# A change to a kernel

A Trainium2 kernel in raw Bass. Each change is traced through the code before it is run; then its result is given, and at the end why.

## The inputs

From the reference program:

~~~python
kernel_name = 'mk_recurrent_d2_jaxref_r8_b607f4'
~~~

The reference program's inputs, by name, type and shape:

~~~text
L0_attn_x: float32 [8, 512, 128]
L0_attn_w_qkv: float32 [128, 384]
L0_attn_b_qkv: float32 [384]
L0_attn_w_proj: float32 [128, 128]
L0_attn_b_proj: float32 [128]
L0_ffn_router_w: float32 [128, 8]
L0_ffn_w1: float32 [8, 128, 352]
L0_ffn_v1: float32 [8, 128, 352]
L0_ffn_w2: float32 [8, 352, 128]
L0_ffn_bias: float32 [128]
L1_attn_Wq: float32 [128, 128]
L1_attn_Wk: float32 [128, 128]
L1_attn_Wv: float32 [128, 128]
L1_attn_Wc: float32 [128, 128]
L1_attn_Ltri: float32 [16, 8, 8]
L1_ffn_Wr: float32 [128, 8]
L1_ffn_br: float32 [8]
L1_ffn_Wi: float32 [8, 128, 512]
L1_ffn_bi: float32 [8, 512]
L1_ffn_Wg: float32 [8, 128, 512]
L1_ffn_bg: float32 [8, 512]
L1_ffn_Wo: float32 [8, 512, 128]
L1_ffn_bo: float32 [8, 128]
L1_ffn_gamma: float32 [8, 128]
L1_ffn_beta: float32 [8, 128]
~~~

## The kernel

This version passes the check below. Parts that the changes do not touch are left out, as marked.

~~~python
from contextlib import ExitStack
import concourse.bass as bass
from concourse import mybir
F32 = mybir.dt.float32
F32R = mybir.dt.float32r
BF16 = mybir.dt.bfloat16
I32 = mybir.dt.int32
U32 = mybir.dt.uint32
ALU = mybir.AluOpType
ACT = mybir.ActivationFunctionType
AX = mybir.AxisListType.X
P = 128
EXPERTS = 8
SEQS = 8
SEQ = 512
QT = SEQ // P
TOK_TILES = SEQS * QT
HEADS = 16
HD = 8
GROUPS = 4
TILE = 512
TILES = 24
CHOICES = 2 * TOK_TILES
EPS_LN = 1e-5
EPS_EXPERT = 1e-12
def build(nc, x, w_qkv, b_qkv, w_proj, b_proj, router_w, w1, v1, w2, ffn_bias,
          Wq, Wk, Wv, Wc, Ltri, Wr, br, Wi, bi, Wg, bg, Wo, bo, gamma, beta, out):
    D = x.shape[2]
    F0 = w1.shape[2]
    F1 = Wi.shape[2]
    SCALE = float(HD) ** -0.5
    CH = [[(0, 128), (128, 128), (256, F0 - 256)], [(c * 128, 128) for c in range(F1 // 128)]]
    FMAX = F1
    DX = D + 1
    slots_x = [nc.dram_tensor(f"slots_x{L}", [TILES * TILE, DX], F32, kind="Internal").ap() for L in range(2)]
    TOKENS, TOKEN_ROW = SEQS * SEQ, TILES * TILE
    token_y = nc.dram_tensor("token_y", [TOKEN_ROW + 2 * TOKENS, D], F32, kind="Internal").ap()
    ctx = ExitStack()
    with ctx:
        def sb(name, shape, dt=F32):
            return ctx.enter_context(nc.sbuf_tensor(name, shape, dt))
        def sem(name):
            return ctx.enter_context(nc.semaphore(name))
        ps = ctx.enter_context(nc.psum_tensor("ps", [P, 8, 512], F32))
        with nc.sbuf_tensor("Km01", [P, 2, 4, SEQ], F32R) as Km01:
# ... lines 46 to 52 left out
        before = sb("before", [P, P], BF16)
# ... lines 54 to 64 left out
        LOQ, LOK, BQ, BK, BV, NROWS = 0, 1, 2, 6, 10, 11
# ... lines 66 to 132 left out
        def stage():
            space = ExitStack()
            count = [0]
            def take(*shape, dt=F32):
                count[0] += 1
                return space.enter_context(nc.sbuf_tensor(f"stage{len(stages)}_{count[0]}", [P, *shape], dt)
                                           )[tuple([slice(None)] * (1 + len(shape)))]
            stages.append(space)
            return take, lambda *shape: take(*shape, dt=F32R)
        stages = []
        take, take_r = stage()
        NZ = TILES * TILE // P
# ... lines 145 to 156 left out
        vT = take(SEQ)
        o_sb = take(SEQ)
        onorm = take(QT, D)
        onT = take(SEQ)
# ... lines 161 to 218 left out
        h_set, down_mm, y_read = two("h_set"), two("down_mm"), two("y_read")
        xb_set, y_set = sem("xb_set"), two("y_set")
        est_chain, evar_set, erstd_set, xhat_set = (
            sem("est_chain"), sem("evar_set"), sem("erstd_set"), sem("xhat_set"))
# ... lines 223 to 231 left out
        k_in, km_zero = sem("k_in"), sem("km_zero")
        st_mm, exp_set, pv_mm, o_read, oT_mm, onorm_set = (
            sem("st_mm"), sem("exp_set"), sem("pv_mm"), sem("o_read"), sem("oT_mm"), sem("onorm_set"))
        rden_set = sem("rden_set")
        vT_mm, vT_set, vtp_mm, vaug_set = sem("vT_mm"), sem("vT_set"), sem("vtp_mm"), sem("vaug_set")
# ... lines 237 to 244 left out
        def spread(ap, axis, shape):
            return ap.unsqueeze(axis).to_broadcast(shape)
        def seq_of(tile, b):
            return tile[:, b, :] if isinstance(b, int) else tile[:, bass.ds(b, 1), :].rearrange("p a n -> p (a n)")
        def rows_of(tile, b):
            return tile[:, b * QT:(b + 1) * QT, :] if isinstance(b, int) else tile[:, bass.ds(b * QT, QT), :]
        def split3(pe, out_ap, w_hi_ap, w_lo_ap, x_hi_ap, x_lo_ap, start=True, stop=True):
            pe.matmul(out_ap, w_hi_ap, x_hi_ap, start=start, stop=False)
            pe.matmul(out_ap, w_hi_ap, x_lo_ap, start=False, stop=False)
            return pe.matmul(out_ap, w_lo_ap, x_hi_ap, start=False, stop=stop)
        def steps(eng, step):
            class Now:
                def __init__(self, u):
                    self.main, self.tail = 0 <= u < 32, 1 <= u <= 32
                    self.max, self.proj, self.low = 0 <= u + 2 < 32, 0 <= u + 3 < 32, 0 <= u + 1 < 32
                    self.first = u < 1
# ... lines 261 to 267 left out
        def chunk_steps(eng, step):
            for m in range(-4, 2):
                step(m, m, 0, lambda n, m=m: 0 <= m + n < TOK_TILES)
            with eng.Fori(0, TOK_TILES // 8 - 1) as k:
                for s in range(2, 10):
                    step(k * 8 + s, s, k, lambda n: True)
            for m in range(26, TOK_TILES + 2):
                step(m, m, 0, lambda n, m=m: 0 <= m + n < TOK_TILES)
        def chunk_of(s, k):
            return k * 2 + (s // 8 * 2 + s % 2), s % 8 // 2
        N_A, N_B = 8, 7
        NDN = [2, 2]
        block = ctx.enter_context(nc.Block())
        @block.sync
        def _(sp):
# ... lines 283 to 300 left out
            def max_rows(u, r, g):
                sp.wait_ge(mhi_set, u + 1)
                sp.wait_ge(mlo_set, u + 1)
                for row, src in ((24, m_hi), (25, m_lo)):
                    dst = Qs[row:P:32, g, :].bitcast(F32)
                    sp.dma_start(dst, src[:, r, :].bitcast(F32)).then_inc(m_in, 16)
            def mask_keys(w, g):
                sp.wait_ge(stack_set, w * 2 + 1)
                for j in range(4):
                    h = slice(32 * j, 32 * j + 32)
                    sp.dma_start(Km[g][h, j, :].bitcast(F32), Ks[h, g % 2, :].bitcast(F32)).then_inc(k_in, 16)
            def attend(u, g, b, now):
                if now.low:
                    max_rows(u + 1, (g + 1) % 2, (g + 1) % GROUPS)
                if now.proj:
                    mask_keys(u + 3, (g + 3) % GROUPS)
            sp.wait_ge(km_zero, 1)
            steps(sp, attend)
            def expert_loads(L):
                nch = len(CH[L])
                F = (F0, F1)[L]
                gate, up, down = ((w1, v1, w2), (Wi, Wg, Wo))[L]
                def expert_of(i):
                    return sp.value_load(eid[0:1, bass.ds(i, 1)], min_val=0, max_val=EXPERTS - 1)
                def load_up(i, r, e=None):
                    e = expert_of(i) if e is None else e
                    for n, w in enumerate((gate, up)):
                        sp.dma_start(wraw[:, r, n * F:(n + 1) * F],
                                     w[bass.ds(e, 1), :, :].rearrange("a p n -> (a p) n")).then_inc(up_in[L][r], 16)
                def load_x(i, r):
                    sp.dma_start(xg[:, r, :, :].rearrange("p k d -> p (k d)"),
                                 slots_x[L][bass.ds(i * TILE, TILE), :].rearrange("(p k) d -> p (k d)", p=P)
                                 ).then_inc(xg_in[L][r], 16)
                def load_down(i, r, e=None):
                    e = expert_of(i) if e is None else e
                    wd = down[bass.ds(e, 1), :, :].rearrange("a f n -> (a f) n")
                    if L == 0:
                        sp.dma_start(wdn[:, r, 0:2, :],
                                     wd[0:2 * P, :].rearrange("(c p) n -> p c n", p=P)).then_inc(dn_in[L][r], 16)
                        sp.dma_start(wdn[0:F - 2 * P, r, 2, :], wd[2 * P:F, :]).then_inc(dn_in[L][r], 16)
                    else:
                        sp.dma_start(wdn[:, r, :, :],
                                     wd.rearrange("(c p) n -> p c n", p=P)).then_inc(dn_in[L][r], 16)
                        sp.dma_start(ebcol[:, r, :],
                                     ebias[:, bass.ds(e, 1), :].rearrange("p a n -> p (a n)")).then_inc(dn_in[L][r], 16)
                def load_vecs(i, r, e=None):
                    e = expert_of(i) if e is None else e
                    for n, w in enumerate((bo, gamma, beta)):
                        sp.dma_start(vecs[:, r, n, :],
                                     w[bass.ds(e, 1), :].to_broadcast([P, D])).then_inc(vec_in[r], 16)
                sp.wait_ge(pos_set[L], 2)
                sp.wait_ge(scattered[L], 16 * CHOICES)
                sp.wait_ge((attn_set, attn1_set)[L], (SEQS + 1, TOK_TILES)[L])
                for i in range(2):
                    load_up(i, i)
                    load_x(i, i)
                    load_down(i, i)
                    if L == 1:
                        load_vecs(i, i)
                sp.wait_ge(w_lo_set[L], 1)
                load_up(2, 0)
                def refill(i, r, down=True, up=True, later=True):
                    e0 = expert_of(i) if L == 1 and later else None
                    e1 = expert_of(i + 1) if down else None
                    e3 = expert_of(i + 3) if up else None
                    if down:
                        sp.wait_ge(down_mm[L], i * nch)
                        load_down(i + 1, 1 - r, e1)
                    if L == 1 and later:
                        sp.wait_ge(y_set[1], i - 1)
                        load_vecs(i, r, e0)
                    if up:
                        sp.wait_ge(w_lo_set[L], i + 2)
                        load_up(i + 3, 1 - r, e3)
                    sp.wait_ge(gT_mm[L], i + 1)
                    sp.wait_ge(ids_set[L], i + 1)
                    if L == 1:
                        sp.wait_ge(xb_set, i + 1)
                    load_x(i + 2, r)
                refill(0, 0, down=False, later=False)
                refill(1, 1, later=False)
                with sp.Fori(1, (TILES - 2) // 2 - 1) as k:
                    refill(k * 2, 0)
                    refill(k * 2 + 1, 1)
                refill(TILES - 4, 0)
                refill(TILES - 3, 1, up=False)
                sp.wait_ge(down_mm[L], (TILES - 2) * nch)
                load_down(TILES - 1, 1)
                if L == 1:
                    for i in (TILES - 2, TILES - 1):
                        sp.wait_ge(y_set[1], i - 1)
                        load_vecs(i, i % 2)
            sp.wait_ge(attn_set, SEQS + 1)
            sp.dma_start(xres[:, :, :], x.rearrange("s (t p) d -> p (s t) d", p=P)).then_inc(ld_x_again, 16)
            def load_outputs(L):
                sp.wait_ge(y_stored[L], 64 * TILES)
                for b in range(SEQS):
                    if b >= 2:
                        sp.wait_ge(z_ready[L], b - 1)
                    for n in range(2):
                        at = TOKEN_ROW + n * TOKENS + b * SEQ
                        sp.dma_start(yg[:, b % 2, n, :, :],
                                     token_y[at:at + SEQ, :].rearrange("(t p) d -> p t d", p=P)
                                     ).then_inc(gathered[L][b % 2], 16)
                    if L == 1 and b >= 2:
                        store_out(b - 2)
            def store_out(b):
                sp.wait_ge(x_set[1], b + 1)
                sp.dma_start(out[b, :, :].rearrange("(t p) d -> p t d", p=P),
                             xres[:, QT * b:QT * (b + 1), :]).then_inc(stored, 16)
            expert_loads(0)
            load_outputs(0)
            def load_chunk(m, s, k, now):
                if now(4):
                    if now(0):
                        sp.wait_ge(qkv_mm, m + 1)
                    b, c = chunk_of(s + 4, k)
                    for n, src in enumerate((xT_hi, xT_lo)):
                        sp.dma_start(xs[:, s % 4, n, :].bitcast(F32),
                                     seq_of(src, b)[:, c * P:(c + 1) * P].bitcast(F32)).then_inc(xs_in[s % 4], 16)
            sp.wait_ge(pos_set[1], 2)
            sp.wait_ge(xlo_set[1], SEQS)
            chunk_steps(sp, load_chunk)
            expert_loads(1)
            load_outputs(1)
            store_out(SEQS - 2)
            store_out(SEQS - 1)
            sp.wait_ge(stored, 16 * SEQS)
        @block.gpsimd
        def _(pool):
            def fill(ap, value):
                pool.memset(ap, value).then_inc(pool_mem, 1)
            for n in (1, 2):
                pool.memset(zeros[:, n * (NZ // 3):(n + 1) * (NZ // 3), :], 0.0).then_inc(zero_set, 1)
            pool.wait_ge(zero_set, 3)
# ... lines 436 to 447 left out
            def keep(ap, pattern, base, mult, op=ALU.is_ge, fill_with=0.0):
                pool.affine_select(out=ap, in_=ap, compare_op=op, fill=fill_with, base=base,
                                   pattern=pattern, channel_multiplier=mult).then_inc(pool_con, 1)
# ... lines 451 to 467 left out
            def outer(m):
                pool.wait_ge(qkv_set, m + 1)
                if m >= 2:
                    pool.wait_ge(kv_lo_set, m - 1)
                four = [P, HEADS, HD, HD]
                by_head = qkv[:, m % 4, :, :].rearrange("p n (h r) -> p n h r", r=HD)
                pool.tensor_tensor(kv[:, m % 2, :, :, :], spread(by_head[:, 1, :, :], 2, four),
                                   spread(by_head[:, 2, :, :], 3, four), ALU.mult).then_inc(kv_set, 1)
            def norm_and_scatter(L):
# ... lines 477 to 480 left out
                if L == 0:
                    pool.wait_ge(slots_zero, 32)
                else:
                    for m in (0, 1):
                        outer(m)
                for n in range(2):
# ... lines 487 to 493 left out
                    for t in range(TOK_TILES):
# ... lines 495 to 498 left out
                        pool.indirect_dma_start(
                            out=slots_x[L], out_offset=bass.IndirectOffsetOnAxis(ap=pos[:, c:c + 1], axis=0),
                            in_=xn[:, t, :], in_offset=None).then_inc(scattered[L], 16)
            def experts(L):
                NW = 2 * (F0, F1)[L]
                nch = len(CH[L])
                def low_weights(i, r):
                    pool.wait_ge(w_hi_set[L], i + 1)
                    pool.tensor_tensor(wu_lo[:, r, 0:NW], wraw[:, r, 0:NW],
                                       wu_hi[:, r, 0:NW].bitcast(F32), ALU.subtract).then_inc(w_lo_set[L], 1)
                def add_bias(i, r, k):
                    pool.wait_ge(vec_in[r], (k + 1) * 48)
                    pool.wait_ge(xg_in[L][r], (k + 1) * 16)
                    if not (isinstance(i, int) and i < 2):
                        pool.wait_ge(y_read[L], i - 1)
                    pool.tensor_tensor(xb[:, r, :, :], xg[:, r, :, 0:D],
                                       spread(vecs[:, r, 0, :], 1, [P, 4, D]), ALU.add).then_inc(xb_set, 1)
                def root(i, r):
                    pool.wait_ge(evar_set, i + 1)
                    pool.tensor_tensor(everstd[:, r, :], everstd[:, r, :], half[:, 0:4], ALU.pow
                                       ).then_inc(erstd_set, 1)
                def rows_of_tile(i, r, stored):
                    pool.wait_ge(ids_set[L], i + 1)
                    if not (isinstance(i, int) and i < 2):
                        pool.wait_ge(y_stored[L], stored * 64)
                    pool.tensor_copy(ids_now[:, r, :], ids[:, i, :] if isinstance(i, int) else
                                     ids[:, bass.ds(i, 1), :].rearrange("p a q -> p (a q)")).then_inc(ids_now_set[L], 1)
                def scatter(i, r):
                    pool.wait_ge(ids_now_set[L], i + 1)
                    pool.wait_ge((y_read[0], y_set[1])[L], i + 1)
                    pool.sem_inc(rows_go[L], 1)
                    for q in range(4):
                        pool.indirect_dma_start(
                            out=token_y, out_offset=bass.IndirectOffsetOnAxis(ap=ids_now[:, r, q:q + 1], axis=0),
                            in_=ysb[:, r, q, :], in_offset=None).then_inc(y_stored[L], 16)
                low_weights(0, 0)
                low_weights(1, 1)
                if L == 0:
                    def rows(i, r):
                        rows_of_tile(i, r, i)
                        scatter(i, r)
# ... lines 540 to 549 left out
                def tile(i, r, k, more=True):
                    if more:
                        low_weights(i + 1, 1 - r)
                    rows_of_tile(i - 1, 1 - r, i - 2)
                    add_bias(i, r, k)
                    root(i - 1, 1 - r)
                    if not (isinstance(i, int) and i < 2):
                        scatter(i - 2, r)
# ... lines 558 to 563 left out
                tile(TILES - 2, 0, TILES // 2 - 1)
                tile(TILES - 1, 1, TILES // 2 - 1, more=False)
                rows_of_tile(TILES - 1, 1, TILES - 2)
                root(TILES - 1, 1)
# ... lines 568 to 574 left out
        def _(pe):
# ... lines 576 to 587 left out
            def combine_weights():
                pe.wait_ge(setup_ev, 1)
                pe.matmul(ps[:, 4, P:2 * P], ldiagT[:, :], ldiagT[:, :], start=True, stop=True).then_inc(pe_setup, 1)
                pe.wait_ge(setup_ev, 2)
                pe.matmul(ps[:, 4, 2 * P:3 * P], bdiag[:, :], w4T[:, 3, :], start=True, stop=True
                          ).then_inc(pe_setup, 1)
            def norm(L):
                def router(b):
                    pe.wait_ge(xhi_set[L], b + 1)
                    pe.wait_ge(xlo_set[L], b + 1)
                    for t in range(QT):
                        at = (b * QT + t) * EXPERTS
                        tok = slice(t * P, (t + 1) * P)
                        for n, (half_x, half_w) in enumerate(((xT_hi, wr_hi), (xT_hi, wr_lo), (xT_lo, wr_hi))):
                            mm = pe.matmul(ps[:, 2, at:at + EXPERTS], half_x[:, b, tok], half_w[:, L, :],
                                           start=(n == 0), stop=(n == 2))
                    mm.then_inc(logit_mm[L], 1)
# ... lines 605 to 615 left out
            def routing(L):
# ... lines 617 to 624 left out
                pe.matmul(ps[:, 5, :], before[:, :], hot_b[:, :, :, :].rearrange("p t k e -> p (t k e)"),
                          start=True, stop=False)
                pe.matmul(ps[:, 5, :], ones64[:, :], carry[:, :, :].rearrange("p c e -> p (c e)"),
                          start=False, stop=True).then_inc(pos_mm[L], 1)
            def attend(u, g, b, now):
                v, w = u + 2, u + 3
                bw = b if g == 0 else b + 1
                for t in range(4):
                    if t == 0 and now.main:
# ... lines 634 to 637 left out
                    for j in range(4):
# ... lines 639 to 645 left out
                        if now.max:
                            if not (isinstance(v, int) and v * 16 + i < 2):
                                pe.wait_ge(max_set, v * 16 + (i - 1))
                            g2 = (g + 2) % GROUPS
                            pe.matmul(ps[:, i % 2, :], Qs[:, g2, t * P:(t + 1) * P], Km[g2][:, j, :],
                                      start=True, stop=True).then_inc(s_mm, 1)
                        if j == 1 and t == 0 and now.tail:
                            output(u - 1, (g + 3) % GROUPS, 3)
                        if j == 1 and t == 0 and now.low:
                            pe.wait_ge(max_set, (u + 2) * 16)
                            if isinstance(u, int) and u == 0:
                                pe.wait_ge(vT_set, 1)
                            if isinstance(u, int) and u >= 2:
                                pe.wait_ge(onorm_set, u - 1)
                            pe.transpose(ps[0:16, 6, 0:P], nmax[:, (g + 1) % 2, :], ident[:, :]).then_inc(nmT_mm, 1)
                        if j == 1 and t >= 1 and now.main:
                            if t == 1:
                                if not now.first:
                                    pe.wait_ge(o_read, u)
                                pe.wait_ge(vaug_set, b + 1)
                            output(u, g, t - 1)
                    if t == 0:
                        if now.proj:
                            if not (isinstance(w, int) and w < 1):
                                pe.wait_ge(lo_set, w * 2)
                            if g == 1 and now.main:
                                pe.wait_ge(attn_set, b + 1)
                            project(1, (g + 3) % GROUPS, bw)
                        if g == 0 and now.main:
                            pe.wait_ge(mhi_set, u + 2)
                            pe.wait_ge(mlo_set, u + 2)
                            pe.wait_ge(vT_set, b + 1)
                            for q in range(QT):
                                mm = pe.transpose(ps[:, 6, q * P:(q + 1) * P], vT[:, q * P:(q + 1) * P], ident[:, :])
                            mm.then_inc(vtp_mm, 1)
                    if t == 1 and now.proj:
                        pe.wait_ge(lo_set, w * 2 + 1)
                        project(0, (g + 3) % GROUPS, bw)
                    if t == 1 and now.tail:
                        if g == 0 and now.main:
                            pe.wait_ge(vaug_set, b + 1)
                        elif now.low:
                            pe.wait_ge(mhi_set, u + 2)
                            pe.wait_ge(mlo_set, u + 2)
                        pe.wait_ge(o_read, u)
                        for q in range(QT):
                            mm = pe.transpose(ps[:, 6, q * P:(q + 1) * P], o_sb[:, q * P:(q + 1) * P], ident[:, :])
                        mm.then_inc(oT_mm, 1)
                    if t == 2:
                        if g == 0 and now.tail:
                            pe.wait_ge(onorm_set, u)
                            for q in range(QT):
                                mm = pe.transpose(ps[:, 6, q * P:(q + 1) * P], onorm[:, q, :], ident[:, :])
                            mm.then_inc(onT_mm, 1)
                        if g == 3 and now.proj:
                            if now.tail:
                                pe.wait_ge(onorm_set, u)
                            elif now.low:
                                pe.wait_ge(mhi_set, u + 2)
                                pe.wait_ge(mlo_set, u + 2)
                            split3(pe, ps[:, 6, :], wv_hi[:, :], wv_lo[:, :], seq_of(xT_hi, b + 1),
                                   seq_of(xT_lo, b + 1)).then_inc(vT_mm, 1)
                    if t == 3:
                        if g == 0 and now.tail:
                            if now.proj:
                                pe.wait_ge(lo_set, (w + 1) * 2)
                            pe.wait_ge(onT_set, b)
                            for q in range(QT):
                                mm = pe.matmul(ps[:, 7, q * P:(q + 1) * P], onT[:, q * P:(q + 1) * P], wproj[:, :],
                                               start=True, stop=True)
                            mm.then_inc(out_mm, 1)
            def project(which, g, bw):
                split3(pe, ps[:, 7, :], ws_hi[:, which, g, :], ws_lo[:, which, g, :],
                       seq_of(xT_hi, bw), seq_of(xT_lo, bw)).then_inc(proj_mm, 1)
            def output(u, g, t):
                pe.wait_ge(exp_set, u * 16 + (4 * t + 4))
                for j in range(4):
                    mm = pe.matmul(ps[32 * j:32 * j + 32, 5, :], vaug[:, t, 4 * g + j, :],
                                   probs[:, t % 2, j, :], start=(t == 0), stop=(t == 3))
                mm.then_inc(pv_mm, 1)
            def experts(L):
                F = (F0, F1)[L]
                nch = len(CH[L])
                last = nch - 1
                def turn(i, r, k):
                    pe.wait_ge(xg_in[L][r], (k + 1) * 16)
                    if not (isinstance(i, int) and i == 0):
                        pe.wait_ge(ghi_set[L], i)
                        pe.wait_ge(glo_set[L], i)
                    for q in range(4):
                        mm = pe.transpose(ps[:, 0, q * P:(q + 1) * P], xg[:, r, q, 0:D], ident[:, :])
                    mm.then_inc(gT_mm[L], 1)
                def up(i, r, f, fresh=False):
                    n, par = i * nch + f, (r * nch + f) % 2
                    at, M = CH[L][f]
# ... lines 741 to 750 left out
                def down(i, r, f, k, fresh=False):
                    n, par = i * nch + f, (r * nch + f) % 2
                    M = CH[L][f][1]
# ... lines 754 to 762 left out
                    mm.then_inc(down_mm[L], 1)
                def tile(i, r, k, fresh=False, more=True):
                    for f in range(nch):
                        if f < last:
                            up(i, r, f + 1, fresh=fresh and r == 0 and f + 1 < 2)
                        elif more:
                            up(i + 1, 1 - r, 0)
                        if f == 0 and more:
                            turn(i + 1, 1 - r, k + r)
                        down(i, r, f, k, fresh=fresh)
                turn(0, 0, 0)
                up(0, 0, 0, fresh=True)
                tile(0, 0, 0, fresh=True)
                tile(1, 1, 0, fresh=True)
# ... lines 777 to 780 left out
                tile(k * 2, 0, k)
                tile(k * 2 + 1, 1, k, more=False)
            def chunk(m, s, k, now):
                if now(-2):
# ... lines 785 to 787 left out
                if now(3):
# ... lines 789 to 793 left out
                    bank = ps[:, 4 + (s + 3) % 2, 0:3 * D]
                    pe.matmul(bank, xs[:, r, 0, :], w[0], start=True, stop=False)
                    pe.matmul(bank, xs[:, r, 0, :], w[1], start=False, stop=False)
                    pe.matmul(bank, xs[:, r, 1, :], w[0], start=False, stop=True).then_inc(qkv_mm, 1)
                def sums(at, mask, start, stop):
                    for n in range(2):
                        for half_kv in (kv_hi, kv_lo):
                            mm = pe.matmul(ps[:, 2 * (at % 2) + n, :], mask[:, :],
                                           half_kv[:, at % 4, n * 512:(n + 1) * 512],
                                           start=start and half_kv is kv_hi, stop=stop and half_kv is kv_lo,
                                           skip_group_check=True)
                    return mm
# ... lines 806 to 810 left out
                if now(-1):
                    pe.wait_ge(weigh_set, m)
                    if (s - 1) % 8 < 6:
                        sums(s - 1, cotri, False, False)
                    pe.wait_ge(y1_set, m)
                    if now(-2):
                        pe.wait_ge(y1T_set, m - 1)
                    pe.transpose(ps[:, 6, 0:P], y1[:, (s - 1) % 2, :], ident[:, :]).then_inc(y1T_mm, 1)
            norm(0)
            combine_weights()
            routing(0)
            pe.wait_ge(setup_done, 1)
            pe.wait_ge(pos_set[0], 2)
            pe.wait_ge(w_stack_set, 1)
            steps(pe, attend)
            pe.wait_ge(attn_set, SEQS + 1)
            experts(0)
            pe.wait_ge(y_read[0], TILES)
            norm(1)
            routing(1)
            pe.wait_ge(pos_set[1], 2)
            chunk_steps(pe, chunk)
            pe.wait_ge(attn1_set, TOK_TILES)
            experts(1)
        @block.scalar
        def _(act):
            ident_f, copy_f = ACT.Identity, ACT.Copy
            def high_tokens(L, b):
                act.wait_ge(tp_done[L], b + 1)
                act.activation(xT_hi[:, b, :], ps[:, b % 2, :], copy_f).then_inc(xhi_set[L], 1)
            def exponentials(L):
                act.wait_ge(z_set[L], 1)
                act.activation(elog[:, :, :], logits[:, :, :], ACT.Exp).then_inc(e_set[L], 1)
            def attend(u, g, b, now):
                g3 = (g + 3) % GROUPS
                w = u + 3
                for t in range(4):
                    for j in range(4):
                        i = t * 4 + j
                        if now.main:
                            if j == 0 and not (now.first and t < 2):
                                act.wait_ge(pv_mm, u * 4 + (t - 1))
                            act.wait_ge(st_mm, u * 16 + (i + 1))
                            act.activation(probs[:, t % 2, j, :], ps[:, 2 + i % 3, :], ACT.Exp,
                                           scale=SCALE).then_inc(exp_set, 1)
                        if (t, j) == (0, 2) and now.low:
                            act.wait_ge(nmT_mm, u + 2)
                            if not (isinstance(u, int) and u + 1 < 2):
                                act.wait_ge(m_in, u * 32)
                            act.activation(m_hi[:, (g + 1) % 2, :], ps[0:16, 6, 0:P], copy_f).then_inc(mhi_set, 1)
                        if (t, j) in ((1, 0), (2, 0)) and now.proj:
                            which = 2 - t
                            act.wait_ge(proj_mm, w * 2 + t)
                            if not (isinstance(w, int) and w < 1):
                                act.wait_ge(stack_set, w * 2 + (t - 2))
                            bias = (BQ, BK)[which] + g3
                            act.activation(Hi[:, which, :], ps[:, 7, :], ident_f,
                                           bias=cols[:, bias:bias + 1]).then_inc(hi_set, 1)
                            act.activation(Lo[:, which, :], ps[:, 7, :], ident_f,
                                           bias=lobias[:, which, g3:g3 + 1],
                                           scale=cols[:, LOQ + which:LOQ + which + 1]).then_inc(lo_set, 1)
                        if (t, j) == (3, 0) and g == 3 and now.proj:
                            act.wait_ge(vT_mm, b + 2)
                            act.activation(vT, ps[:, 6, :], ident_f, bias=cols[:, BV:BV + 1]).then_inc(vT_set, 1)
                        if (t, j) == (3, 0) and g == 0 and now.tail:
                            act.wait_ge(onT_mm, b)
                            act.activation(onT, ps[:, 6, :], copy_f).then_inc(onT_set, 1)
            def experts(L):
                nch = len(CH[L])
                def high_rows(i, r):
                    act.wait_ge(gT_mm[L], i + 1)
                    act.activation(gT_hi[:, r, :], ps[:, 0, :], copy_f).then_inc(ghi_set[L], 1)
                def write_y(i, r, k):
                    act.wait_ge(down_mm[L], (i + 1) * nch)
                    act.wait_ge(ids_now_set[L], i + 1)
                    act.activation(ysb[:, r, :, :].rearrange("p q d -> p (q d)"), ps[:, 5 + r, :], copy_f
                                   ).then_inc(y_read[L], 1)
                def tile(i, r, k, first=False, last=False):
                    for f in range(nch):
                        n, par, M = i * nch + f, (r * nch + f) % 2, CH[L][f][1]
                        if L == 1 and f == 0:
                            act.wait_ge(dn_in[L][r], (k + 1) * 16 * NDN[L])
                        if not (first and r == 0 and f < 2):
                            act.wait_ge(h_set[L], n - 1)
                        act.wait_ge(gate_mm[L], n + 1)
                        if L == 0:
                            act.activation(gact[0:M, par, :], ps[0:M, 1 + 2 * par, :], ACT.Gelu).then_inc(act_set[L], 1)
                        else:
                            act.activation(gact[:, par, :], ps[:, 1 + 2 * par, :], ACT.Gelu,
                                           bias=ebcol[:, r, f:f + 1]).then_inc(gelu_set, 1)
# ... lines 901 to 918 left out
            def chunk(m, s, k, now):
                if now(1):
                    act.wait_ge(kv_set, m + 2)
                    act.activation(kv_hi[:, (s + 1) % 4, :], kv[:, (s + 1) % 2, :, :, :].rearrange("p h e d -> p (h e d)"),
                                   copy_f).then_inc(kv_hi_set, 1)
                if now(3):
                    act.wait_ge(qkv_mm, m + 4)
                    if now(-1):
                        act.wait_ge(weigh_set, m)
                    act.activation(qkv[:, (s + 3) % 4, :, :].rearrange("p n d -> p (n d)"),
                                   ps[:, 4 + (s + 3) % 2, 0:3 * D], copy_f).then_inc(qkv_set, 1)
                if now(-2):
                    b, c = chunk_of(s - 2, k)
                    t = b * QT + c
                    act.wait_ge(out1_mm, m - 1)
                    act.activation(attn[:, t, :] if isinstance(t, int) else
                                   attn[:, bass.ds(t, 1), :].rearrange("p a d -> p (a d)"),
                                   ps[:, 7, 0:P], copy_f).then_inc(attn1_set, 1)
                if now(-1):
                    act.wait_ge(y1T_mm, m)
                    act.activation(y1T[:, (s - 1) % 2, :], ps[:, 6, 0:P], copy_f).then_inc(y1T_set, 1)
            def gate(L, b):
                r = b % 2
                act.wait_ge(z_ready[L], b + 1)
                if b >= 2:
                    act.wait_ge(x_set[L], b - 1)
                act.activation(sg[:, r, :, :], zg[:, r, :, :], ACT.Silu).then_inc(silu_set[L], 1)
# ... lines 946 to 964 left out
        def _(dve):
            links = [0]
            def link(ins):
                ins.then_inc(dve_chain, 1)
                links[0] += 1
                dve.wait_ge(dve_chain, links[0])
            def split(hi, lo, src):
                link(dve.tensor_copy(hi, src))
                link(dve.tensor_tensor(lo, src, hi.bitcast(F32), ALU.subtract))
# ... lines 974 to 993 left out
            def setup_end():
                dve.wait_ge(pe_setup, 1)
                link(dve.tensor_copy(cols[:, :], ps[:, 7, 0:NROWS]))
                for which in range(2):
                    lo_col = cols[:, LOQ + which:LOQ + which + 1]
                    at = (BQ, BK)[which]
                    link(dve.tensor_scalar(sign[:, which:which + 1], lo_col, -2.0, 1.0, ALU.mult, ALU.add))
                    link(dve.tensor_scalar(lobias[:, which, :], cols[:, at:at + 4], lo_col, None, ALU.mult))
                dve.wait_ge(pe_setup, 2)
                link(dve.tensor_copy(w4T[:, :, :].rearrange("p n m -> p (n m)"), ps[:, 5, :]))
# ... lines 1004 to 1010 left out
                link(dve.tensor_scalar(ebias[:, :, 4:8], ps[:, 3, nb:2 * nb].rearrange("p (e c) -> p e c", e=EXPERTS),
                                       0.5, None, ALU.mult))
                dve.wait_ge(pe_setup, 3)
                dve.tensor_copy(bdiag[:, :], ps[:, 4, P:2 * P]).then_inc(setup_ev, 1)
                dve.wait_ge(pe_setup, 4)
                dve.tensor_copy(wcomb[:, :], ps[:, 4, 2 * P:3 * P]).then_inc(setup_done, 1)
            def statistics(L, b):
                tiles = range(b * QT, (b + 1) * QT)
                for t in tiles:
                    ins = dve.bn_stats(stats[:, t, :], xres[:, t, :])
                link(ins)
                for t in tiles:
                    ins = dve.bn_aggr(mv[:, t, :], stats[:, t, :])
                link(ins)
                t = slice(b * QT, (b + 1) * QT)
                dve.tensor_scalar(veps[:, t], mv[:, t, 1], EPS_LN, None, ALU.add).then_inc(veps_set[L], 1)
            def normed(L, b):
                dve.wait_ge(rstd_set[L], b + 1)
                if L == 1:
                    dve.wait_ge(scattered[0], 16 * CHOICES)
                for t in range(b * QT, (b + 1) * QT):
                    ins = dve.tensor_scalar(xn[:, t, 0:D], xres[:, t, :], mv[:, t, 0:1], rstd[:, t:t + 1],
                                            ALU.subtract, ALU.mult)
                ins.then_inc(xn_set[L], 1)
            def low_tokens(L, b):
                dve.wait_ge(xhi_set[L], b + 1)
                dve.wait_ge(tp_done[L], b + 1)
                dve.tensor_tensor(xT_lo[:, b, :], ps[:, b % 2, :], xT_hi[:, b, :].bitcast(F32),
                                  ALU.subtract).then_inc(xlo_set[L], 1)
            def routing(L):
# ... lines 1041 to 1044 left out
                if L == 0:
                    link(dve.tensor_copy(logits[:, :, :], raw))
                else:
                    link(dve.tensor_tensor(logits[:, :, :], raw, spread(br_bc[:, :], 1, S3), ALU.add))
                link(dve.tensor_reduce(lmax[:, :], logits[:, :, :], AX, ALU.max))
# ... lines 1050 to 1070 left out
                dve.tensor_tensor(carry[:, :, :], spread(before64[:, :], 2, C3), spread(tot[:, :], 1, C3),
                                  ALU.mult).then_inc(carry_set[L], 1)
                dve.wait_ge(pos_mm[L], 1)
                E3 = [P, EXPERTS, EXPERTS]
                link(dve.tensor_copy(off[:, :], ps[:, 4, 0:EXPERTS]))
                link(dve.tensor_tensor(cmp8[:, :, :], spread(off[:, :], 2, E3), spread(thr[:, :], 1, E3), ALU.is_gt))
                link(dve.tensor_reduce(ntile[:, :], cmp8[:, :, :], AX, ALU.add))
                link(dve.tensor_tensor(cmp8[:, :, :], before8[:, :, :], spread(ntile[:, :], 1, E3), ALU.mult))
                link(dve.tensor_reduce(first[:, :], cmp8[:, :, :], AX, ALU.add))
                link(dve.tensor_scalar(off[:, :], first[:, :], float(TILE), None, ALU.mult))
                W3 = [P, CHOICES, EXPERTS]
                link(dve.tensor_tensor(posw[:, :, :], ps[:, 5, :].rearrange("p (c e) -> p c e", e=EXPERTS),
                                       spread(off[:, :], 1, W3), ALU.add))
                link(dve.tensor_tensor(posw[:, :, :], posw[:, :, :],
                                       hot[:, :, :, :].rearrange("p t k e -> p (t k) e"), ALU.mult))
                link(dve.tensor_reduce(posf[:, :], posw[:, :, :], AX, ALU.add))
                if L == 1:
                    dve.wait_ge(z_ready[0], SEQS)
                dve.tensor_copy(pos[:, :], posf[:, :]).then_inc(pos_set[L], 1)
                N3 = [1, TILES, EXPERTS - 1]
                link(dve.tensor_tensor(ecmp[:, :, :], spread(first[0:1, 1:EXPERTS], 1, N3),
                                       spread(tile_no[:, :], 2, N3), ALU.is_le))
                link(dve.tensor_reduce(eidf[:, :], ecmp[:, :, :], AX, ALU.add))
                dve.tensor_copy(eid[:, :], eidf[:, :]).then_inc(pos_set[L], 1)
            def attend(u, g, b, now):
                g3, g2, gt = (g + 3) % GROUPS, (g + 2) % GROUPS, (g + 3) % GROUPS
                v, w = u + 2, u + 3
                for t in range(4):
                    for j in range(4):
                        i = t * 4 + j
                        if now.max:
                            dve.wait_ge(s_mm, v * 16 + (i + 1))
                            at = j * 4 + t
                            dve.tensor_reduce(nmax[:, g % 2, at:at + 1], ps[:, i % 2, :], AX, ALU.max,
                                              negate=True).then_inc(max_set, 1)
                        if (t, j) == (0, 3) and now.low:
                            dve.wait_ge(mhi_set, u + 2)
                            dve.wait_ge(nmT_mm, u + 2)
                            if not (isinstance(u, int) and u + 1 < 2):
                                dve.wait_ge(m_in, u * 32)
                            r = (g + 1) % 2
                            dve.tensor_tensor(m_lo[:, r, :], ps[0:16, 6, 0:P], m_hi[:, r, :].bitcast(F32),
                                              ALU.subtract).then_inc(mlo_set, 1)
                        if (t, j) == (0, 2) and now.tail:
                            dve.wait_ge(pv_mm, u * 4)
                            dve.tensor_copy(o_sb, ps[:, 5, :]).then_inc(o_read, 1)
                        if (t, j) == (1, 0) and g == 0 and now.main:
                            dve.wait_ge(vtp_mm, b + 1)
                            dve.tensor_copy(vaug[:, :, :, 0:HD],
                                            ps[:, 6, :].rearrange("p (t h r) -> p t h r", t=QT, r=HD)).then_inc(vaug_set, 1)
                        if (t, j) in ((1, 3), (2, 3)) and now.proj:
                            which = 2 - t
                            dst = (Qs[:, g3, :], Ks[:, g3 % 2, :])[which]
                            dve.wait_ge(hi_set, w * 2 + t)
                            dve.wait_ge(lo_set, w * 2 + t)
                            if not (isinstance(u, int) and u < 1):
                                dve.wait_ge(st_mm, u * 16)
                            if which == 1 and not (isinstance(w, int) and w < 2):
                                dve.wait_ge(k_in, w * 64)
                            dve.scalar_tensor_tensor(dst, Hi[:, which, :].bitcast(F32), sign[:, which:which + 1],
                                                     Lo[:, which, :], ALU.mult, ALU.add).then_inc(stack_set, 1)
                        if (t, j) == (2, 1) and now.tail:
                            dve.wait_ge(oT_mm, u)
                            turned = ps[:, 6, :].rearrange("p (q j r) -> p q j r", q=QT, j=4)
                            dve.reciprocal(rden[:, :, :], turned[:, :, :, HD]).then_inc(rden_set, 1)
                            dve.wait_ge(rden_set, u)
                            dve.tensor_tensor(onorm[:, :, 32 * gt:32 * gt + 32].rearrange("p q (j r) -> p q j r", j=4),
                                              turned[:, :, :, 0:HD], spread(rden[:, :, :], 3, [P, QT, 4, HD]),
                                              ALU.mult).then_inc(onorm_set, 1)
                        if (t, j) == (3, 3) and g == 0 and now.tail:
                            dve.wait_ge(out_mm, b)
                            dve.tensor_tensor(rows_of(attn, b - 1), ps[:, 7, :].rearrange("p (q d) -> p q d", q=QT),
                                              spread(bproj_bc[:, :], 1, [P, QT, D]), ALU.add).then_inc(attn_set, 1)
            def experts(L):
                NW = 2 * (F0, F1)[L]
                nch = len(CH[L])
                def high_weights(i, r, k):
                    dve.wait_ge(up_in[L][r], (k + 1) * 32)
                    dve.tensor_copy(wu_hi[:, r, 0:NW], wraw[:, r, 0:NW]).then_inc(w_hi_set[L], 1)
                def low_rows(i, r):
                    dve.wait_ge(gT_mm[L], i + 1)
                    dve.wait_ge(ghi_set[L], i + 1)
                    dve.tensor_copy(ids[:, i, :] if isinstance(i, int) else
                                    ids[:, bass.ds(i, 1), :].rearrange("p a q -> p (a q)"),
                                    xg[:, r, :, D]).then_inc(ids_set[L], 1)
                    dve.tensor_tensor(gT_lo[:, r, :], ps[:, 0, :], gT_hi[:, r, :].bitcast(F32),
                                      ALU.subtract).then_inc(glo_set[L], 1)
                def finish(i, r, k):
                    dve.wait_ge(down_mm[L], (i + 1) * nch)
# ... lines 1160 to 1172 left out
                    dve.wait_ge(est_chain, i * 10 + 7)
                    dve.tensor_scalar(emean[:, :], eagg[:, 0, :], 0.5, None, ALU.mult).then_inc(est_chain, 1)
                    dve.tensor_tensor(eagg[:, 3, :], eagg[:, 1, :], eagg[:, 1, :], ALU.mult).then_inc(est_chain, 1)
                    dve.tensor_scalar(eagg[:, 4, :], eagg[:, 2, :], 1.0 / D, EPS_EXPERT, ALU.mult, ALU.add
# ... lines 1177 to 1180 left out
                def normalize(i, r):
                    dve.wait_ge(erstd_set, i + 1)
                    y = ysb[:, r, :, :]
                    for q in range(4):
                        ins = dve.scalar_tensor_tensor(y[:, q, :], y[:, q, :], emean[:, q:q + 1], vecs[:, r, 1, :],
                                                       ALU.subtract, ALU.mult)
                    ins.then_inc(xhat_set, 1)
                    dve.wait_ge(xhat_set, i + 1)
                    for q in range(4):
                        ins = dve.scalar_tensor_tensor(y[:, q, :], y[:, q, :], everstd[:, r, q:q + 1], vecs[:, r, 2, :],
                                                       ALU.mult, ALU.add)
                    ins.then_inc(y_set[L], 1)
                def tile(i, r, k, first=False, last=False):
                    for f in range(nch):
                        n, par, M = i * nch + f, (r * nch + f) % 2, CH[L][f][1]
# ... lines 1196 to 1198 left out
                        if L == 0:
                            dve.wait_ge(up_mm[L], n + 1)
                            dve.tensor_tensor(hT[0:M, par, :], ps[0:M, 2 + 2 * par, :], gact[0:M, par, :],
                                              ALU.mult).then_inc(h_set[L], 1)
                        else:
                            dve.scalar_tensor_tensor(hT[:, par, :], gsig[:, par, :], 1.0, gact[:, par, :],
                                                     ALU.add, ALU.mult).then_inc(h_set[L], 1)
# ... lines 1206 to 1246 left out
            def combine(L):
                if L == 0:
                    dve.wait_ge(ld_x_again, 16)
                def weigh(b):
# ... lines 1251 to 1254 left out
                    for q in range(QT):
                        ins = dve.tensor_scalar(zg[:, r, q, :], yg[:, r, 0, q, :],
                                                wsel[:, b * QT + q, 0:1], None, ALU.mult)
                    link(ins)
                    for q in range(QT):
# ... lines 1260 to 1266 left out
                def add(b):
                    r = b % 2
                    dve.wait_ge(silu_set[L], b + 1)
                    link(dve.tensor_tensor(sg[:, r, :, :], sg[:, r, :, :], rows_of(attn, b), ALU.mult))
                    ins = dve.tensor_tensor(rows_of(xres, b), rows_of(xres, b), sg[:, r, :, :], ALU.add)
                    ins.then_inc(x_set[L], 1)
# ... lines 1273 to 1313 left out
_INS = ['L0_attn_x', 'L0_attn_w_qkv', 'L0_attn_b_qkv', 'L0_attn_w_proj', 'L0_attn_b_proj', 'L0_ffn_router_w',
# ... lines 1315 to 1317 left out
def kernel(**inputs):
    import numpy as np
    import concourse.bacc as bacc
    from concourse.bass_utils import run_bass_kernel_spmd
    nc = bacc.Bacc("TRN2", target_bir_lowering=False, num_devices=1)
    arrays, args = {}, []
    for name in _INS:
        a = np.ascontiguousarray(inputs[name])
        arrays[f"in_{name}"] = a
        args.append(nc.dram_tensor(f"in_{name}", a.shape, mybir.dt.from_np(a.dtype), kind="ExternalInput").ap())
    shape = inputs['L0_attn_x'].shape
    args.append(nc.dram_tensor("out_x", shape, F32, kind="ExternalOutput").ap())
# ... lines 1330 to 1333 left out
~~~

## The check

Each version is built for the chip and then run in the instruction-level simulator with its race detector on. The run must end, and the outputs must be finite and agree with the reference within bounds. A version can fail by a data race, a semaphore race, a deadlock, NaN or inf, wrong values, a read of memory that it has not written, or a refusal by the build. The simulator fills memory that was never written with NaN and refuses most reads of bytes that still belong to an earlier tile.

## Change 1, to the kernel above

~~~diff
--- before.py
+++ after.py
@@ -359,16 +359,12 @@
                         load_vecs(i, i)
                 sp.wait_ge(w_lo_set[L], 1)
                 load_up(2, 0)
-                def refill(i, r, down=True, up=True, later=True):
-                    e0 = expert_of(i) if L == 1 and later else None
+                def refill(i, r, down=True, up=True):
                     e1 = expert_of(i + 1) if down else None
                     e3 = expert_of(i + 3) if up else None
                     if down:
                         sp.wait_ge(down_mm[L], i * nch)
                         load_down(i + 1, 1 - r, e1)
-                    if L == 1 and later:
-                        sp.wait_ge(y_set[1], i - 1)
-                        load_vecs(i, r, e0)
                     if up:
                         sp.wait_ge(w_lo_set[L], i + 2)
                         load_up(i + 3, 1 - r, e3)
@@ -377,8 +373,11 @@
                     if L == 1:
                         sp.wait_ge(xb_set, i + 1)
                     load_x(i + 2, r)
-                refill(0, 0, down=False, later=False)
-                refill(1, 1, later=False)
+                    if L == 1 and down:
+                        sp.wait_ge(y_set[1], i)
+                        load_vecs(i + 1, 1 - r, e1)
+                refill(0, 0, down=False)
+                refill(1, 1)
                 with sp.Fori(1, (TILES - 2) // 2 - 1) as k:
                     refill(k * 2, 0)
                     refill(k * 2 + 1, 1)
@@ -387,9 +386,8 @@
                 sp.wait_ge(down_mm[L], (TILES - 2) * nch)
                 load_down(TILES - 1, 1)
                 if L == 1:
-                    for i in (TILES - 2, TILES - 1):
-                        sp.wait_ge(y_set[1], i - 1)
-                        load_vecs(i, i % 2)
+                    sp.wait_ge(y_set[1], TILES - 2)
+                    load_vecs(TILES - 1, 1)
             sp.wait_ge(attn_set, SEQS + 1)
             sp.dma_start(xres[:, :, :], x.rearrange("s (t p) d -> p (s t) d", p=P)).then_inc(ld_x_again, 16)
             def load_outputs(L):
@@ -853,6 +851,9 @@
                             act.wait_ge(st_mm, u * 16 + (i + 1))
                             act.activation(probs[:, t % 2, j, :], ps[:, 2 + i % 3, :], ACT.Exp,
                                            scale=SCALE).then_inc(exp_set, 1)
+                        if (t, j) == (0, 3) and now.tail:
+                            act.wait_ge(pv_mm, u * 4)
+                            act.activation(o_sb, ps[:, 5, :], copy_f).then_inc(o_read, 1)
                         if (t, j) == (0, 2) and now.low:
                             act.wait_ge(nmT_mm, u + 2)
                             if not (isinstance(u, int) and u + 1 < 2):
@@ -1111,9 +1112,6 @@
                             r = (g + 1) % 2
                             dve.tensor_tensor(m_lo[:, r, :], ps[0:16, 6, 0:P], m_hi[:, r, :].bitcast(F32),
                                               ALU.subtract).then_inc(mlo_set, 1)
-                        if (t, j) == (0, 2) and now.tail:
-                            dve.wait_ge(pv_mm, u * 4)
-                            dve.tensor_copy(o_sb, ps[:, 5, :]).then_inc(o_read, 1)
                         if (t, j) == (1, 0) and g == 0 and now.main:
                             dve.wait_ge(vtp_mm, b + 1)
                             dve.tensor_copy(vaug[:, :, :, 0:HD],
~~~

### Trace

**Step 1. The diff, hunk by hunk.**
- `refill`: loses `later` and `e0`. The `load_vecs(i, r, e0)` behind `y_set[1] >= i - 1` is gone. `vecs`, `vec_in`, layer 1 only.
- End of `refill`: adds `y_set[1] >= i`, then `load_vecs(i + 1, 1 - r, e1)`, when `L == 1 and down`. The first two calls lose `later=False`.
- After the loop: the two final loads become one, `vecs` for tile 23 in slot 1 behind `y_set[1] >= 22`.
- ACT `attend`: adds at (0, 3), when `now.tail`, a wait `pv_mm >= u * 4` and a copy of PSUM bank 5 to `o_sb`, incrementing `o_read`.
- DVE `attend`: removes the same wait, copy and increment at (0, 2).

**Step 2. Coverage of the `vecs` loads.** Tiles 0 and 1 are loaded by the starting loop, slots 0 and 1. `refill(0, 0, down=False)` loads none. `refill(1, 1)` loads tile 2 into slot 0 behind `y_set >= 1`. `Fori(1, 10)` runs refills 2 to 19 and loads tiles 3 to 20. For k=5, refill(10, 0) loads tile 11 into slot 1 behind `y_set >= 10`. Refill(20, 0) loads 21; refill(21, 1, up=False) still has `down` true, so `e1` exists and tile 22 goes to slot 0. The tail loads 23 into slot 1. Each tile is loaded once with the right parity, so `vec_in[r] >= (k + 1) * 48` counts three DMAs of 16 per use, as needed.

**Step 3. Can a load overwrite `vecs` still being read?** Tile i+1 goes into the slot of tile i-1. The last reads there are in `normalize(i - 1)`, whose last instruction makes `y_set` equal i. The Pool read in `add_bias(i - 1)` finishes earlier, as that tile's statistics and `normalize` consume its result. The wait is `y_set >= i`, and the old code loading tile i+1 also waited for i. The guard is unchanged; only its place on the SP queue moved.

**Step 4. Does the moved wait close a cycle on SP?** Before blocking on `y_set >= i`, refill(i) has issued down(i+1), up(i+3) and x(i+2); vecs(i) came from refill(i-1). The chain to `y_set = i` runs through Pool's `tile(i)`: `low_weights(i + 1)`, `rows_of_tile(i - 1)`, `add_bias(i)`, `root(i - 1)`. Up(i+1), x(i) and vecs(i) are already issued. Only `load_down(i + 2)` is newly behind this wait; it feeds tile i+2's `ebcol` and down matmuls. Load up(i+4) and x(i+3) were already behind `y_set >= i` in the old refill(i+1).

Could DVE's `normalize(i - 1)` stand behind tile i+2's down weights? The call sites are left out (DVE `experts`, partly). The printed chain already needs `normalize(i - 1)` before vecs(i+1), hence before `add_bias(i + 1)`. Nothing printed makes tile i-1's normalisation need tile i+2's down weights. First trip: refill(1) waits for tile 0, whose weights, rows and vectors came from the starting loop. Last: `y_set >= 22` needs root(21) in Pool's `tile(22)` after `add_bias(22)`, whose vectors refill(21) issued. No cycle appears.

**Step 5. Counts of `o_read`.** `now.tail` holds for u = 1 to 32, giving 32 increments, one per step, now only from ACT among the printed lines. PE's `o_read >= u` at t == 1 matches u=1, u=16 and u=32. `if not now.first` skips u=0.

**Step 6. New ACT order and deadlock.** At u=1, ACT runs exp 0, 1, 2, `m_hi`, exp 3, then waits `pv_mm >= 4`. The fourth increment comes from `output(0, 0, 3)`, which PE issues at t=0, j=1 of u=1; it needs `exp_set >= 16`, all from step 0. PE's first wait on the new result is at t == 1, after its t=0 work. The `m_hi` copy before it needs `nmT_mm >= u + 2`, which PE issues at the same j=1 after `output`, needing older `max_set` and `onorm_set` values. Its `m_in >= u * 32` counts row stores issued by SP in earlier steps. At u=32 `main` is false: before the copy ACT only waits `pv_mm >= 128`, and `output(31, 3, 3)` supplies it. PE's score-matmul lines (639-645) are left out; exp 3 comes before the copy, so ACT needs scores 0 to 3 from PE's t=0 pass and nothing after `o_read`. No wait returns to itself.

**Step 7. `o_sb` write after read.** DVE formerly followed its own `oT_mm` wait from the previous step. ACT has no such wait: can it overwrite `o_sb` while step u-1's transposes read it? PE issues those transposes at t == 1 of step u-1, and `output(u - 1, ..., 3)` at t=0 of step u. The Trainium skill's TensorE page states that matmuls start and complete in program order, and a transpose is a matmul in transpose mode. So `pv_mm >= u * 4` implies the transposes finished. The write is ordered.

**Step 8. What else used DVE's removed `pv_mm` wait?** The `vaug` rewrite at (1, 0) when g=0 must follow the last reading of the previous sequence's `vaug`, by `output(u - 1, 3, 3)`. At u=4, b=1, DVE still has `vtp_mm >= 2`. PE issues that transpose group in `if t == 0:` after the j loop, and `output(3, 3, 3)` was issued at j == 1 inside it. PE's completion order again carries the fact. `nmax` rewrites wait on `s_mm`, `Qs`/`Ks` writes on `st_mm` and `k_in`, `onorm` on `oT_mm`; none borrowed the lost wait.

**Step 9. Bank 5 and the new operand.** The reader is now ACT. PE's next write, `output(u, g, 0)` at t == 1, follows `o_read >= u`; `pv_mm` orders the read after the previous writes. No DVE access to bank 5 remains in `attend`. Earlier DVE reads of bank 5 precede `pos_set`, which PE awaits before `steps`. The Trainium skill's PSUM page lets ScalarE read PSUM at any dtype; source and destination are fp32 [128, 512], one bank, and Copy does not change the values. The four 32-row outputs cover all 128 partitions, so no unwritten bytes are read.

**Step 10. End of stage.** The last ACT write to `o_sb`, at u=32, reaches `attn_set` through `o_read`, `oT_mm`, `onorm_set`, `onT_mm`, `out_mm`. Later stages wait on `attn_set >= SEQS + 1`, so reuse of those bytes stays ordered.

**Step 11. Weighing.** No printed line yields a fault. The riskiest new access is ACT's write of `o_sb`, closed by `act.wait_ge(pv_mm, u * 4)` with PE's in-order completion; next is `vaug`, closed by `dve.wait_ge(vtp_mm, b + 1)`. What remains is the unseen placement of DVE's `normalize`. The forecast is a pass.

Verdict before the run: it passes the check (chance of passing: 88 in 100).

### Result

The version failed with a data race.

~~~text
PsumBankConflict: PSUM bank conflict (core 0): PE WRITE(ps) and the earlier DVE READ(ps) both use PSUM bank 6, partitions 0-31, and nothing orders them: the earlier instruction is DVE instruction #875 and engine PE is only synchronized with DVE instructions through #873.
Prior Instruction I-7015 : DVE TensorTensor wait:S[rden_set]>=30 out=[dt.float32@stage2_10_set+32:[[512, 128], [128, 4], [1, 32]]] in=[dt.float32@ps_set+3072:[[4096, 128], [32, 16], [1, 8]], dt.float32@rden_set:[[16, 128], [1, 16], [0, 8]]] op=AluOpType.mult  update:S[onorm_set]++1
Current Instruction I-3488 :  PE Matmult wait:S[o_read]>=31 out=[dt.float32@ps_set+3072:[[4096, 128], [1, 128]]] in=[dt.float32@ident_set:[[128, 128], [1, 128]], dt.float32@stage2_9_set:[[512, 128], [1, 128]]] start_tensor_calc=True stop_tensor_calc=True is_transpose=True tile_size=(128, 128) tile_position=(0, 0) 
~~~

## Trying a fix

DVE #875 is the normalising `tensor_tensor` of u=30: it waits `rden_set>=30`, reads bank 6 and raises `onorm_set`. The PE instruction is the first `o_sb` transpose of u=31, behind `o_read>=31`. At u=31 both `g == 0` and `now.low` (u + 1 < 32) are false, so `o_read` is its only wait there. Before the change DVE raised it, after its own u=30 read; now ACT does, which says nothing of that read. Earlier steps still get DVE's progress from `mlo_set` or `vaug_set`. At u=32 `main` is false too, so the same gap opens. PE must wait for the previous normalisation, `onorm_set >= u - 1`. An `else` there serves both steps and keeps the copy on ACT. Other printed bank 6 writers retain DVE waits.

~~~diff
--- before.py
+++ after.py
@@ -686,4 +686,6 @@
                             pe.wait_ge(mhi_set, u + 2)
                             pe.wait_ge(mlo_set, u + 2)
+                        else:
+                            pe.wait_ge(onorm_set, u - 1)
                         pe.wait_ge(o_read, u)
                         for q in range(QT):
~~~

The `else` runs at u=31 and u=32, waiting for counts 30 and 31. Each follows DVE's last bank 6 read of the preceding step and needs only `oT_mm` of that step, already issued by PE, so no cycle forms. No count or space changes. The remaining risk is a fault in layer 1, where the moved `vecs` loads meet left-out DVE call sites; the trace found no cycle there, so a pass is likely. Chance of passing: 88 in 100.

The patched version passed the check.

The pass confirms that the added wait closes the race and that the moved `vecs` loads and the ACT copy hold in the check; the patched version was not run on a chip. It cures the fault and keeps the whole change. It gives up only PE's freedom to start the `o_sb` transposes of the last two steps before the previous `onorm`. The wait at u=32 was not tested alone.

## Why change 1 failed

A wait on a compute instruction's increment orders what the increment's own engine computed before it. While DVE copied `o_sb`, `o_read` followed the previous step's `turned` read in DVE's queue and so protected bank 6 too. By the Trainium skill's PSUM page, a TensorE write and a VectorE read overlapping on one bank and quadrant raise `PSUM_COLLISION`, and the reader mostly gets wrong data. Whether they overlap on a chip was not tested.

The trace in hindsight. The hole lies between steps 5 and 8; no step asked who else reads bank 6. Step 5 counted `o_read` and stopped at matching values, without asking what the increment's engine had carried. Step 7 followed `o_sb`, step 9 only bank 5. Step 8 asked what the removed DVE `pv_mm` wait had protected and listed DVE's own writes, but not what PE had learned from a DVE increment.

The assumption was that `o_read` means only "bank 5 has been copied". The printed code shows more: `pe.wait_ge(o_read, u)` stands directly before transposes into `ps[:, 6, ...]`, which DVE reads as `turned`, and the if/elif above it can be evaluated at the last two steps.

Step 11's "No printed line yields a fault" was false: it named the unseen `normalize` as the remaining risk, while the deciding lines were printed. The arithmetic of steps 2 and 5 stands.

To carry over. When an instruction and its semaphore increment move to another engine, list at each waiter every earlier access that the wait also ordered, both the old engine's own and those it had itself waited for. Then evaluate the remaining conditional waits at every trip where their conditions can turn false, the first and last trips above all.
